# Interleaving of the routing-and-dispatch generators with the attention loop

A Trainium2 kernel in Tile, reviewed for correctness before it was run.

## The reference

~~~python
import numpy as np
import jax
import jax.numpy as jnp
def _softmax(x, axis=-1):
    return jax.nn.softmax(x, axis=axis)
def _gelu(x):
    return jax.nn.gelu(x, approximate=True)
def _silu(x):
    return jax.nn.silu(x)
def _sigmoid(x):
    return jax.nn.sigmoid(x)
def _layernorm(x, axis=-1, eps=1e-05):
    m = jnp.mean(x, axis=axis, keepdims=True)
    v = jnp.var(x, axis=axis, keepdims=True)
    return (x - m) / jnp.sqrt(v + eps)
def _scatter_add(tgt, idx, src, axis=0):
    return tgt.at[idx].add(src)
def _segment_sum(src, seg, n):
    return jax.ops.segment_sum(src, seg, n)
kernel_name = 'mk_xattn_ffn_d1_seqx_r4_61b588'
def setup_inputs(seed: int=0):
    np.random.seed(seed)
    _w = jnp.asarray
    def _rec_inputs():
        import jax
        import jax.numpy as jnp
        _rk = jax.random.key(seed)
        x = 0.0002279 + 0.9999 * jax.random.normal(jax.random.fold_in(_rk, 1), (4, 1024, 256), jnp.float32)
        _lenS = 1024 - jax.random.randint(jax.random.fold_in(_rk, 7), (4,), 0, max(1, 1024 // 4) + 1, jnp.int32)
        _lenS2 = 77 - jax.random.randint(jax.random.fold_in(_rk, 8), (4,), 0, max(1, 77 // 4) + 1, jnp.int32)
        _ctx_1024P = jax.random.normal(jax.random.fold_in(_rk, 11), (4, 16, 256), jnp.float32)
        _ctx_1024c = jax.random.dirichlet(jax.random.fold_in(_rk, 511), 0.3 * jnp.ones((16,), jnp.float32), (4, 77))
        _ctx_1024t = jnp.einsum('bsk,bkd->bsd', _ctx_1024c, _ctx_1024P)
        _ctx_1024t = _ctx_1024t * jax.lax.rsqrt(jnp.mean(jnp.square(_ctx_1024t)) + 1e-12) * 0.953939
        ctx_1024 = -0.000392918 + 0.999932 * (_ctx_1024t + 0.3 * jax.random.normal(jax.random.fold_in(_rk, 611), (4, 77, 256), jnp.float32))
        fside_Bx16_0 = 0.119436 + 0.907674 * jax.random.normal(jax.random.fold_in(_rk, 12), (4, 16), jnp.float32)
        return (x, ctx_1024, fside_Bx16_0)
    x, ctx_1024, fside_Bx16_0 = _rec_inputs()
    def _L0_xattn_setup():
        import jax, jax.numpy as jnp
        import numpy as np
        DIM = 256
        HEADS = 16
        DIM_HEAD = 64
        INNER = HEADS * DIM_HEAD
        EPS = 1e-05
        def layernorm(x, w, b):
            mu = jnp.mean(x, axis=-1, keepdims=True)
            var = jnp.mean(jnp.square(x - mu), axis=-1, keepdims=True)
            return (x - mu) * jax.lax.rsqrt(var + EPS) * w + b
        key = jax.random.key(seed)
        ks = jax.random.split(key, 9)
        b, n1, n2 = (4, 1024, 64)
        x = jax.random.normal(ks[0], (b, n1, DIM), dtype=jnp.float32)
        latents = jax.random.normal(ks[1], (b, n2, DIM), dtype=jnp.float32)
        shift = jax.random.normal(ks[2], (b, HEADS), dtype=jnp.float32)
        scale = jax.random.normal(ks[3], (b, HEADS), dtype=jnp.float32)
        s = 1.0 / np.sqrt(DIM)
        Wq = jax.random.normal(ks[4], (DIM, INNER), dtype=jnp.float32) * s
        Wkv = jax.random.normal(ks[5], (DIM, 2 * INNER), dtype=jnp.float32) * s
        Wout = jax.random.normal(ks[6], (INNER, DIM), dtype=jnp.float32) * (1.0 / np.sqrt(INNER))
        ln1_w = jnp.ones((DIM,), jnp.float32)
        ln1_b = jnp.zeros((DIM,), jnp.float32)
        ln2_w = jnp.ones((DIM,), jnp.float32)
        ln2_b = jnp.zeros((DIM,), jnp.float32)
        return {'x': x, 'latents': latents, 'shift': shift, 'scale': scale, 'ln1_w': ln1_w, 'ln1_b': ln1_b, 'ln2_w': ln2_w, 'ln2_b': ln2_b, 'Wq': Wq, 'Wkv': Wkv, 'Wout': Wout}
    _L0_xattn_all = _L0_xattn_setup()
    _L0_xattn_in = {k: v for k, v in _L0_xattn_all.items() if k in ('ln1_w', 'ln1_b', 'ln2_w', 'ln2_b', 'Wq', 'Wkv', 'Wout')}
    del _L0_xattn_all
    def _L0_ffn_setup():
        import jax, jax.numpy as jnp
        import numpy as np
        NUM_EXPERTS_TOTAL = 9
        TOP_K = 2
        key = jax.random.key(seed)
        k0, k1, k2, k3, k4 = jax.random.split(key, 5)
        B, S, H, I = (2, 512, 256, 704)
        E = NUM_EXPERTS_TOTAL
        x = jax.random.normal(k0, (B, S, H), dtype=jnp.float32)
        Wr = jax.random.normal(k1, (H, E), dtype=jnp.float32) * 0.02
        Wg = jax.random.normal(k2, (E, H, I), dtype=jnp.float32) * 0.02
        Wu = jax.random.normal(k3, (E, H, I), dtype=jnp.float32) * 0.02
        Wd = jax.random.normal(k4, (E, I, H), dtype=jnp.float32) * 0.02
        return {'x': x, 'Wr': Wr, 'Wg': Wg, 'Wu': Wu, 'Wd': Wd}
    _L0_ffn_all = _L0_ffn_setup()
    _L0_ffn_in = {k: v for k, v in _L0_ffn_all.items() if k in ('Wr', 'Wg', 'Wu', 'Wd')}
    del _L0_ffn_all
    return {'x': x, 'ctx_1024': ctx_1024, 'fside_Bx16_0': fside_Bx16_0, 'L0_xattn_ln1_w': _L0_xattn_in['ln1_w'], 'L0_xattn_ln1_b': _L0_xattn_in['ln1_b'], 'L0_xattn_ln2_w': _L0_xattn_in['ln2_w'], 'L0_xattn_ln2_b': _L0_xattn_in['ln2_b'], 'L0_xattn_Wq': _L0_xattn_in['Wq'], 'L0_xattn_Wkv': _L0_xattn_in['Wkv'], 'L0_xattn_Wout': _L0_xattn_in['Wout'], 'L0_ffn_Wr': _L0_ffn_in['Wr'], 'L0_ffn_Wg': _L0_ffn_in['Wg'], 'L0_ffn_Wu': _L0_ffn_in['Wu'], 'L0_ffn_Wd': _L0_ffn_in['Wd']}
def reference(x, ctx_1024, fside_Bx16_0, L0_xattn_ln1_w, L0_xattn_ln1_b, L0_xattn_ln2_w, L0_xattn_ln2_b, L0_xattn_Wq, L0_xattn_Wkv, L0_xattn_Wout, L0_ffn_Wr, L0_ffn_Wg, L0_ffn_Wu, L0_ffn_Wd):
    import jax
    import jax.numpy as jnp
    def _L0_xattn_ref(x, latents, shift, scale, ln1_w, ln1_b, ln2_w, ln2_b, Wq, Wkv, Wout):
        import jax, jax.numpy as jnp
        import numpy as np
        DIM = 256
        HEADS = 16
        DIM_HEAD = 64
        INNER = HEADS * DIM_HEAD
        EPS = 1e-05
        def layernorm(x, w, b):
            mu = jnp.mean(x, axis=-1, keepdims=True)
            var = jnp.mean(jnp.square(x - mu), axis=-1, keepdims=True)
            return (x - mu) * jax.lax.rsqrt(var + EPS) * w + b
        b = x.shape[0]
        xn = layernorm(x, ln1_w, ln1_b)
        ln = layernorm(latents, ln2_w, ln2_b)
        q = ln @ Wq
        kv = xn @ Wkv
        k, v = jnp.split(kv, 2, axis=-1)
        q = q.reshape(b, -1, HEADS, DIM_HEAD)
        k = k.reshape(b, -1, HEADS, DIM_HEAD)
        v = v.reshape(b, -1, HEADS, DIM_HEAD)
        q = q * (1.0 + scale[:, None, :, None]) + shift[:, None, :, None]
        attn_scale = DIM_HEAD ** (-0.5)
        qk = jnp.einsum('bihd,bjhd->bhij', q.astype(jnp.float32), k.astype(jnp.float32)) * attn_scale
        attn = jax.nn.softmax(qk, axis=-1).astype(v.dtype)
        out = jnp.einsum('bhij,bjhd->bihd', attn, v)
        out = out.reshape(b, -1, INNER)
        return out @ Wout
    def _L0_ffn_ref(x, Wr, Wg, Wu, Wd):
        import jax, jax.numpy as jnp
        import numpy as np
        NUM_EXPERTS_TOTAL = 9
        TOP_K = 2
        B, S, H = x.shape
        E = NUM_EXPERTS_TOTAL
        T = B * S
        logits = jnp.einsum('bsh,he->bse', x, Wr)
        probs = jax.nn.softmax(logits, axis=-1)
        topk_w, topk_idx = jax.lax.top_k(probs, TOP_K)
        topk_w = topk_w / jnp.sum(topk_w, axis=-1, keepdims=True)
        xf = x.reshape(T, H)
        wf = topk_w.reshape(T, TOP_K)
        idxf = topk_idx.reshape(T, TOP_K)
        cw = jnp.zeros((T, E), dtype=x.dtype).at[jnp.arange(T)[:, None], idxf].add(wf)
        gate = jax.nn.silu(jnp.einsum('th,ehi->tei', xf, Wg))
        hidden = gate * jnp.einsum('th,ehi->tei', xf, Wu)
        out = jnp.einsum('tei,eih,te->th', hidden, Wd, cw)
        return out.reshape(B, S, H)
    x = x + _L0_xattn_ref(ctx_1024, _layernorm(x, axis=-1), fside_Bx16_0, fside_Bx16_0, L0_xattn_ln1_w, L0_xattn_ln1_b, L0_xattn_ln2_w, L0_xattn_ln2_b, L0_xattn_Wq, L0_xattn_Wkv, L0_xattn_Wout)
    x = x + _L0_ffn_ref(_layernorm(x, axis=-1), L0_ffn_Wr, L0_ffn_Wg, L0_ffn_Wu, L0_ffn_Wd)
    return x
_drawn_inputs = setup_inputs
def setup_inputs(seed=0):
    import zlib
    import numpy as np
    out = dict(_drawn_inputs(seed))
    spreads = {'L0_xattn_ln1_w': (1.0, 0.2),
     'L0_xattn_ln1_b': (0.0, 0.1),
     'L0_xattn_ln2_w': (1.0, 0.2),
     'L0_xattn_ln2_b': (0.0, 0.282)}
    factors = {'L0_ffn_Wr': 3.867, 'L0_ffn_Wg': 3.44, 'L0_ffn_Wu': 3.399, 'L0_ffn_Wd': 3.408}
    for name, (base, spread) in spreads.items():
        noise = np.random.default_rng([zlib.crc32(name.encode()), seed]).standard_normal(out[name].shape)
        drawn = base * np.exp(spread * noise) if base else spread * noise
        out[name] = jnp.asarray(drawn.astype(out[name].dtype))
    for name, factor in factors.items():
        out[name] = (out[name] * factor).astype(out[name].dtype)
    return out
~~~

## The kernel before

This version deadlocked:

~~~text
DeadlockException: Deadlock detected!
Tile x5_3929 (needed by I-3930, InstDMACopy from kernel.py::384) is waiting for a slot of tag 'x' of pool 'io' (bufs=3); all of that tag's slots are held by x2_1871, x3_2574, x4_3285.
Tile c3_0_4669 (needed by I-4670, InstDMACopy from kernel.py::366) is waiting for a slot of tag 'c0' of pool 'apool' (bufs=1); all of that tag's slots are held by c2_0_3320.
Tile c3_1_4676 (needed by I-4677, InstDMACopy from kernel.py::366) is waiting for a slot of tag 'c1' of pool 'apool' (bufs=1); all of that tag's slots are held by c2_1_3327.
Tile c3_2_4683 (needed by I-4684, InstDMACopy from kernel.py::366) is waiting for a slot of tag 'c2' of pool 'apool' (bufs=1); all of that tag's slots are held by c2_2_3334.
Tile xs2_0_2_4194 (needed by I-4195, InstActivation from kernel.py::500) is waiting for a slot of tag 'xs' of pool 'zp' (bufs=2); all of that tag's slots are held by xs2_0_0_4028, xs2_0_1_4042.
Tile kl3_0_4665 (needed by I-4666, InstDMACopy from kernel.py::362) is waiting for a slot of tag 'kl0' of pool 'apool' (bufs=1); all of that tag's slots are held by kl2_0_3316.
Tile kl3_1_4672 (needed by I-4673, InstDMACopy from kernel.py::362) is waiting for a slot of tag 'kl1' of pool 'apool' (bufs=1); all of that tag's slots are held by kl2_1_3323.
Tile kl3_2_4679 (needed by I-4680, InstDMACopy from kernel.py::362) is waiting for a slot of tag 'kl2' of pool 'apool' (bufs=1); all of that tag's slots are held by kl2_2_3330.
[cut]
~~~

~~~python
from contextlib import ExitStack, nullcontext
import concourse.bass as bass
import concourse.tile as tile
from concourse import mybir
from concourse.masks import make_identity
from concourse._compat import with_exitstack
F32 = mybir.dt.float32
F32R = mybir.dt.float32r
F16 = mybir.dt.float16
I32 = mybir.dt.int32
AF = mybir.ActivationFunctionType
ALU = mybir.AluOpType
AX = mybir.AxisListType
PSUM = bass.MemoryType.PSUM
P = 128
EPS = 1e-5
XS = 10
WS = 13
@with_exitstack
def kernel_body(
    ctx: ExitStack,
    tc: tile.TileContext,
    x: bass.AP,
    ctx_in: bass.AP,
    fside: bass.AP,
    ln1_w: bass.AP,
    ln1_b: bass.AP,
    ln2_w: bass.AP,
    ln2_b: bass.AP,
    wq: bass.AP,
    wkv: bass.AP,
    wout: bass.AP,
    wr: bass.AP,
    wg: bass.AP,
    wu: bass.AP,
    wd: bass.AP,
    out: bass.AP,
):
    nc = tc.nc
    V, S, G, T = nc.vector, nc.scalar, nc.gpsimd, nc.tensor
    B, N, D = x.shape
    J = ctx_in.shape[1]
    H = fside.shape[1]
    INNER = wq.shape[1]
    DH = INNER // H
    E, _, FF = wg.shape
    C = D // P
    NP = H // 2
    TB = 512
    NS = TB // P
    NB = B * N // TB
    BPB = N // TB
    TOK = B * N
    HJ = H * J
    NV = -(-HJ // P)
    VT = HJ - (NV - 1) * P
    NF = FF // P
    FT = FF - NF * P
    assert FT == 64 and DH == 64 and C == 2 and NB * NS * P == TOK
    ATT_SCALE = DH**-0.5
    HG = ((0, 6), (6, 12), (12, 16))
    FP = ((0, 256), (256, 512), (512, FF))
    NBLK = -(-(2 * TOK + E * (P - 1)) // P)
    ROW = D + E + 1
    x_v = x.flatten_outer_dims().rearrange("(b p s) d -> b p s d", p=P, s=NS)
    out_f = out.flatten_outer_dims()
    out_v = out_f.rearrange("(b p s) d -> b p s d", p=P, s=NS)
    kd = [nc.dram_tensor(f"kd{b}", (P, C, HJ), F32).ap() for b in range(B)]
    vd = [nc.dram_tensor(f"vd{b}", (HJ, D), F32).ap() for b in range(B)]
    cd = nc.dram_tensor("cd", (2, B, HJ), F32).ap()
    xg = nc.dram_tensor("xg", (E * TOK, ROW), F32).ap()
    const = ctx.enter_context(tc.tile_pool(name="const", bufs=1))
    wpool = ctx.enter_context(tc.tile_pool(name="wpool", bufs=1))
    stage = ExitStack()
    wst = stage.enter_context(tc.tile_pool(name="wst", bufs=2))
    ident = const.tile([P, P], F32, name="ident")
    make_identity(nc, ident)
    ident16 = const.tile([P, P], F16, name="ident16")
    V.tensor_copy(ident16, ident)
    ones16 = const.tile([P, P], F16, name="ones16")
    V.memset(ones16, 1.0)
    ones32 = const.tile([P, P], F32, name="ones32")
    V.memset(ones32, 1.0)
    tri16 = const.tile([P, P], F16, name="tri16")
    G.affine_select(
        out=tri16, in_=ones16, pattern=[[1, P]], compare_op=ALU.is_gt, fill=0.0, base=0,
        channel_multiplier=-1,
    )
    onesr = const.tile([2, P], F32R, name="onesr")
    V.tensor_copy(onesr, ones32[:2])
    pcol = const.tile([P, 1], F32, name="pcol")
    G.iota(pcol, pattern=[[0, 1]], base=0, channel_multiplier=1, allow_small_or_imprecise_dtypes=True)
    tokf = const.tile([P, NB * NS], F32, name="tokf")
    G.iota(
        tokf, pattern=[[TB, NB], [1, NS]], base=0, channel_multiplier=NS,
        allow_small_or_imprecise_dtypes=True,
    )
    rank = const.tile([P, E], F32, name="rank")
    enum = const.tile([P, E], F32, name="enum")
    eoff = const.tile([P, E], F32, name="eoff")
    for e in range(E):
        V.memset(rank[:, e : e + 1], float(E - e))
        V.memset(enum[:, e : e + 1], float(e))
        V.memset(eoff[:, e : e + 1], float(e * TOK))
    wr_sb = const.tile([P, C, E], F32, name="wr_sb")
    lnwb = const.tile([P, 8], F32, name="lnwb")
    mcum = const.tile([P, E], F16, name="mcum")
    V.memset(mcum, 0.0)
    wmax = const.tile([P, 3 * E], F32, name="wmax")
    wmax2 = const.tile([P, 3 * E], F32, name="wmax2")
    wscl = const.tile([P, 3 * E], F32, name="wscl")
    winv = const.tile([P, 3 * E], F32, name="winv")
    wgu = wpool.tile([P, E, C, 2, 2 * FF], F16, name="wgu")
    def wgu_at(c, k, g, part):
        lo, hi = FP[k]
        n = hi - lo
        at = 4 * lo + part * 2 * n + g * n
        return c * 4 * FF + at, n
    def rsqrt(pool, v, k, name, n=P):
        t = pool.tile([P, k], F32, tag="rs_t", name=f"rst_{name}")
        r = pool.tile([P, k], F32, tag="rs_r", name=f"rsr_{name}")
        V.tensor_scalar(t[:n].bitcast(I32), v[:n].bitcast(I32), 1, None, ALU.logical_shift_right)
        V.tensor_scalar(
            r[:n].bitcast(I32), t[:n].bitcast(I32), -1.0, float(0x5F3759DF), ALU.mult, ALU.add
        )
        for _ in range(3):
            V.tensor_tensor(t[:n], r[:n], r[:n], ALU.mult)
            V.scalar_tensor_tensor(t[:n], t[:n], -0.5, v[:n], ALU.mult, ALU.mult)
            V.scalar_tensor_tensor(r[:n], t[:n], 1.5, r[:n], ALU.add, ALU.mult)
        return r
    with ExitStack() as su:
        sst = su.enter_context(tc.tile_pool(name="sst", bufs=2))
        s1 = su.enter_context(tc.tile_pool(name="s1", bufs=1))
        ps = su.enter_context(tc.tile_pool(name="ps_set", bufs=7, space=PSUM))
        def pst(name):
            return ps.tile([P, TB], F32, tag="p", name=name)
        kT = s1.tile([P, NP, B, J], F32, name="kT")
        vT = s1.tile([P, NP, B * J], F32, name="vT")
        wqT = s1.tile([P, NP, D], F32, name="wqT")
        wo_sb = s1.tile([P, NP, D], F32, name="wo_sb")
        sc8 = s1.tile([P, NP, B], F32, name="sc8")
        cf = s1.tile([P, NP, B], F32, name="cf")
        hsel = s1.tile([P, NP, H], F32, name="hsel")
        with tc.tile_pool(name="s2", bufs=1) as s2:
            cx = s2.tile([P, B, D], F32, name="cx")
            kC = s2.tile([P, NP, B, J], F32, name="kC")
            wq_sb = s2.tile([P, C, INNER], F32, name="wq_sb")
            nc.sync.dma_start(out=cx[:J], in_=ctx_in.rearrange("b j d -> j b d"))
            lnrow = s2.tile([8, P], F32, name="lnrow")
            for i, t in enumerate((ln1_w, ln1_b, ln2_w, ln2_b)):
                nc.sync.dma_start(out=lnrow[C * i : C * i + C, :], in_=t.rearrange("(c p) -> c p", p=P))
            wkv_sb = s2.tile([P, C, 2 * INNER], F32, name="wkv_sb")
            wkv_v = wkv.rearrange("(c p) f -> p c f", p=P)
            nc.sync.dma_start(out=wkv_sb[:, :, 0:INNER], in_=wkv_v[:, :, 0:INNER])
            nc.sync.dma_start(out=wq_sb, in_=wq.rearrange("(c p) f -> p c f", p=P))
            fs = s2.tile([P, B, NP, 2], F32, name="fs")
            nc.sync.dma_start(
                out=fs.rearrange("p b n t -> p (b n t)"),
                in_=fside.rearrange("b h -> (b h)").partition_broadcast(P),
            )
            nc.sync.dma_start(out=wkv_sb[:, :, INNER:], in_=wkv_v[:, :, INNER:])
            nc.sync.dma_start(out=wo_sb, in_=wout.rearrange("(n p) d -> p n d", p=P))
            nc.sync.dma_start(out=wr_sb, in_=wr.rearrange("(c p) e -> p c e", p=P))
            zrow = s2.tile([P, ROW], F32, name="zrow")
            V.memset(zrow, 0.0)
            nc.sync.dma_start(
                out=xg.rearrange("(e r) w -> r e w", r=TOK)[0:P],
                in_=zrow.unsqueeze(1).to_broadcast([P, E, ROW]),
            )
            pl = pst("pl")
            T.transpose(pl[:, 0:8], lnrow, ident[:8, :8])
            V.tensor_copy(lnwb, pl[:, 0:8])
            sh8 = s2.tile([P, NP, B], F32, name="sh8")
            for t in range(2):
                half = slice(64 * t, 64 * t + 64)
                V.tensor_scalar_mul(
                    sh8[half], fs[half, :, :, t].rearrange("p b n -> p n b"), ATT_SCALE
                )
            V.tensor_scalar_add(sc8, sh8, ATT_SCALE)
            G.memset(hsel, 0.0)
            for n in range(NP):
                for t in range(2):
                    G.memset(hsel[64 * t : 64 * t + 64, n, 2 * n + t : 2 * n + t + 1], 1.0)
            st = s2.tile([P, B, 6], F32, name="cst")
            mv = s2.tile([P, B, 2], F32, name="cmv")
            for b in range(B):
                V.bn_stats(st[:J, b, :], cx[:J, b, :])
                V.bn_aggr(mv[:J, b, :], st[:J, b, :])
            ve = s2.tile([P, B], F32, name="cve")
            V.tensor_scalar_add(ve[:J], mv[:J, :, 1], EPS)
            r = rsqrt(s2, ve, B, "c", J)
            for b in range(B):
                V.tensor_scalar(
                    cx[:J, b, :], cx[:J, b, :], mv[:J, b, 0:1], r[:J, b : b + 1],
                    ALU.subtract, ALU.mult,
                )
            cT = s2.tile([P, C, B * J], F32, name="cT")
            for c in range(C):
                pt = pst(f"pct{c}")
                for b in range(B):
                    T.transpose(
                        pt[:, b * J : (b + 1) * J], cx[:J, b, c * P : (c + 1) * P], ident[:J, :J]
                    )
                S.activation(
                    cT[:, c, :], pt[:, : B * J], AF.Identity,
                    bias=lnwb[:, C + c : C + c + 1], scale=lnwb[:, c : c + 1],
                )
            pb = pst("pb")
            for n in range(NP):
                for c in range(C):
                    T.matmul(
                        pb[:, n : n + 1], wq_sb[:, c, n * P : (n + 1) * P],
                        lnwb[:, 3 * C + c : 3 * C + c + 1], start=(c == 0), stop=(c == C - 1),
                    )
            qb = s2.tile([P, NP], F32, name="qb")
            V.tensor_copy(qb, pb[:, :NP])
            V.tensor_tensor(cf, sc8, qb.unsqueeze(2).to_broadcast([P, NP, B]), ALU.mult)
            V.tensor_tensor(cf, cf, sh8, ALU.add)
            for n in range(NP):
                pk = pst(f"pk{n}")
                for c in range(C):
                    T.matmul(
                        pk[:, : B * J], wkv_sb[:, c, n * P : (n + 1) * P], cT[:, c, :],
                        start=(c == 0), stop=(c == C - 1),
                    )
                pk3 = pk[:, : B * J].rearrange("p (b j) -> p b j", b=B)
                wide = [P, B, J]
                V.tensor_tensor(kT[:, n], pk3, sc8[:, n, :].unsqueeze(2).to_broadcast(wide), ALU.mult)
                V.tensor_tensor(kC[:, n], pk3, cf[:, n, :].unsqueeze(2).to_broadcast(wide), ALU.mult)
            for n in range(NP):
                pw = pst(f"pw{n}")
                for c in range(C):
                    T.transpose(pw[:, c * P : (c + 1) * P], wq_sb[:, c, n * P : (n + 1) * P], ident)
                S.copy(wqT[:, n, :], pw[:, :D])
            for n in range(NP):
                pv = pst(f"pv{n}")
                for c in range(C):
                    T.matmul(
                        pv[:, : B * J], wkv_sb[:, c, INNER + n * P : INNER + (n + 1) * P], cT[:, c, :],
                        start=(c == 0), stop=(c == C - 1),
                    )
                S.copy(vT[:, n, :], pv[:, : B * J])
            pc = pst("pc")
            for n in range(NP):
                T.matmul(
                    pc[:H, : B * J], hsel[:, n, :], kC[:, n].rearrange("p b j -> p (b j)"),
                    start=(n == 0), stop=(n == NP - 1),
                )
            chi = s2.tile([H, B * J], F32R, name="chi")
            clo = s2.tile([H, B * J], F32R, name="clo")
            S.copy(chi, pc[:H, : B * J])
            V.tensor_tensor(clo, pc[:H, : B * J], chi, ALU.subtract)
            for i, t in enumerate((chi, clo)):
                nc.sync.dma_start(
                    out=cd[i].rearrange("b (h j) -> h b j", h=H),
                    in_=t.bitcast(F32).rearrange("h (b j) -> h b j", b=B),
                )
        with tc.tile_pool(name="s3", bufs=1) as s3:
            for c in range(C):
                ks = s3.tile([P, B, HJ], F32, tag="ks", bufs=2, name=f"ks{c}")
                w2 = lnwb[:, 2 * C + c : 2 * C + c + 1]
                for h in range(H):
                    rows = slice((h % 2) * DH, (h % 2) * DH + DH)
                    pk = pst(f"pkk{c}_{h}")
                    T.matmul(
                        pk[:, : B * J], wqT[rows, h // 2, c * P : (c + 1) * P],
                        kT[rows, h // 2].rearrange("p b j -> p (b j)"), start=True, stop=True,
                    )
                    pk3 = pk[:, : B * J].rearrange("p (b j) -> p b j", b=B)
                    cols = slice(h * J, (h + 1) * J)
                    if h % 2:
                        V.tensor_scalar_mul(ks[:, :, cols], pk3, w2)
                    else:
                        S.activation(ks[:, :, cols], pk3, AF.Copy, scale=w2)
                for b in range(B):
                    nc.sync.dma_start(out=kd[b][:, c, :], in_=ks[:, b, :])
        with tc.tile_pool(name="s4", bufs=2) as s4:
            for g in range(-(-B * J // P)):
                r0, r1 = g * P, min((g + 1) * P, B * J)
                m = r1 - r0
                vs = s4.tile([P, H, D], F32, tag="vs", name=f"vs{g}")
                for h in range(H):
                    rows = slice((h % 2) * DH, (h % 2) * DH + DH)
                    pv = pst(f"pvv{g}_{h}")
                    T.matmul(
                        pv[:m, :D], vT[rows, h // 2, r0:r1], wo_sb[rows, h // 2, :],
                        start=True, stop=True,
                    )
                    if h % 2:
                        V.tensor_copy(vs[:m, h, :], pv[:m, :D])
                    else:
                        S.copy(vs[:m, h, :], pv[:m, :D])
                for b in range(B):
                    a, z = max(r0, b * J), min(r1, (b + 1) * J)
                    if a < z:
                        nc.sync.dma_start(
                            out=vd[b].rearrange("(h j) d -> j h d", h=H)[a - b * J : z - b * J],
                            in_=vs[a - r0 : z - r0],
                        )
        for e in range(E):
            for g, w in enumerate((wg, wu, wd)):
                wv = w[e].rearrange("a b -> (a b)").rearrange("(p c f) -> p c f", p=P, c=C)
                for c, m in enumerate((wmax, wmax2)):
                    t = wst.tile([P, FF], F32, tag="wst", name=f"wm{e}_{g}_{c}")
                    nc.sync.dma_start(out=t, in_=wv[:, c])
                    V.tensor_reduce(
                        m[:, g * E + e : g * E + e + 1], t, AX.X, ALU.max,
                        apply_absolute_value=True,
                    )
        V.tensor_tensor(wmax, wmax, wmax2, ALU.max)
        pm = pst("pm")
        T.transpose(pm[: 3 * E, :P], wmax, ident)
        mrow = sst.tile([3 * E, 1], F32, name="mrow")
        V.tensor_reduce(mrow, pm[: 3 * E, :P], AX.X, ALU.max)
        V.tensor_scalar_max(mrow, mrow, float(2.0**-100))
        mdiag = sst.tile([3 * E, 3 * E], F32, name="mdiag")
        V.tensor_scalar_mul(mdiag, ident[: 3 * E, : 3 * E], mrow)
        T.matmul(pm[:, P : P + 3 * E], ones32[: 3 * E, :], mdiag, start=True, stop=True)
        V.tensor_copy(wmax, pm[:, P : P + 3 * E])
        wi = wmax.bitcast(I32)
        V.tensor_scalar(wi, wi, 0x7F800000, None, ALU.bitwise_and)
        V.tensor_scalar(
            wscl.bitcast(I32), wi, -1.0, float((254 + WS) << 23), ALU.mult, ALU.add
        )
        V.tensor_scalar(
            winv.bitcast(I32), wscl.bitcast(I32), -1.0, float(254 << 23), ALU.mult, ALU.add
        )
    def prepare_gate_up(e, g):
        w = (wg, wu)[g]
        scl = wscl[:, g * E + e : g * E + e + 1]
        flat = wgu[:, e].rearrange("p c h f -> p (c h f)")
        for c in range(C):
            t = wst.tile([P, FF], F32, tag="wst", name=f"wgu{e}_{g}_{c}")
            nc.sync.dma_start(out=t, in_=w[e, c * P : (c + 1) * P, :])
            for k in range(3):
                lo, hi = FP[k]
                a, n = wgu_at(c, k, g, 0)
                z, _ = wgu_at(c, k, g, 1)
                S.activation(flat[:, a : a + n], t[:, lo:hi], AF.Copy, scale=scl)
                V.scalar_tensor_tensor(
                    flat[:, z : z + n], t[:, lo:hi], scl, flat[:, a : a + n],
                    ALU.mult, ALU.subtract,
                )
    att = ExitStack()
    apool = att.enter_context(tc.tile_pool(name="apool", bufs=1))
    io = att.enter_context(tc.tile_pool(name="io", bufs=2))
    zp = att.enter_context(tc.tile_pool(name="zp", bufs=2))
    ep = att.enter_context(tc.tile_pool(name="ep", bufs=2))
    tp = att.enter_context(tc.tile_pool(name="tp", bufs=3))
    stat = att.enter_context(tc.tile_pool(name="stat", bufs=3))
    ps_s = att.enter_context(tc.tile_pool(name="ps_s", bufs=3, space=PSUM))
    ps_t = att.enter_context(tc.tile_pool(name="ps_t", bufs=2, space=PSUM))
    ps_o = att.enter_context(tc.tile_pool(name="ps_o", bufs=1, space=PSUM))
    ps_m = att.enter_context(tc.tile_pool(name="ps_m", bufs=2, space=PSUM))
    def load_keys(b):
        ks = []
        for g, (h0, h1) in enumerate(HG):
            cols = slice(h0 * J, h1 * J)
            n = (h1 - h0) * J
            kh = apool.tile([P, C, n], F32R, tag=f"kh{g}", name=f"kh{b}_{g}")
            kl = apool.tile([P, C, n], F32R, tag=f"kl{g}", name=f"kl{b}_{g}")
            nc.sync.dma_start(out=kl.bitcast(F32), in_=kd[b][:, :, cols])
            S.copy(kh, kl.bitcast(F32))
            V.tensor_tensor(kl, kl.bitcast(F32), kh, ALU.subtract)
            ct = apool.tile([2, n], F32R, tag=f"c{g}", name=f"c{b}_{g}")
            nc.sync.dma_start(out=ct.bitcast(F32), in_=cd[:, b, cols])
            ks.append((kh, kl, ct))
        return ks
    def load_values(b):
        vh = apool.tile([P, NV, D], F32R, tag="vh", name=f"vh{b}")
        vl = apool.tile([P, NV, D], F32R, tag="vl", name=f"vl{b}")
        nc.sync.dma_start(
            out=vl[:, : NV - 1].bitcast(F32),
            in_=vd[b][: (NV - 1) * P].rearrange("(n p) d -> p n d", p=P),
        )
        nc.sync.dma_start(out=vl[:VT, NV - 1].bitcast(F32), in_=vd[b][(NV - 1) * P :])
        for m, a, z in ((P, 0, 5), (P, 5, NV - 1), (VT, NV - 1, NV)):
            raw = vl[:m, a:z].bitcast(F32)
            S.copy(vh[:m, a:z], raw)
            G.tensor_tensor(vl[:m, a:z], raw, vh[:m, a:z], ALU.subtract)
        return vh, vl
    def load_block(b):
        xt = io.tile([P, NS, D], F32, tag="x", bufs=3, name=f"x{b}")
        nc.sync.dma_start(out=xt, in_=x_v[b])
        st = stat.tile([P, NS, 6], F32, tag="bn", name=f"bn{b}")
        mv = stat.tile([P, NS, 2], F32, tag="mv", name=f"mv{b}")
        for s in range(NS):
            V.bn_stats(st[:, s, :], xt[:, s, :])
            V.bn_aggr(mv[:, s, :], st[:, s, :])
        ve = stat.tile([P, NS], F32, tag="ve", name=f"ve{b}")
        V.tensor_scalar(ve, mv[:, :, 1], 1.0 + EPS, EPS * EPS, ALU.mult, ALU.add)
        r = rsqrt(stat, ve, NS, f"a{b}")
        sc = stat.tile([P, NS, 2], F32, tag="sc", name=f"sc{b}")
        V.tensor_copy(sc[:, :, 0], r)
        V.scalar_tensor_tensor(sc[:, :, 1], mv[:, :, 0], -1.0, r, ALU.mult, ALU.mult)
        return xt, sc
    def queries(b, s, blk):
        xt, sc = blk
        nm = f"{b}_{s}"
        z = zp.tile([P, D], F32, tag="z", bufs=1, name=f"z{nm}")
        S.activation(z, xt[:, s, :], AF.Identity, bias=sc[:, s, 1:2], scale=sc[:, s, 0:1])
        pz = ps_m.tile([P, TB], F32, tag="m", name=f"pz{nm}")
        for c in range(C):
            T.transpose(pz[:, c * P : (c + 1) * P], z[:, c * P : (c + 1) * P], ident)
        zh = zp.tile([P, D], F32R, tag="zh", name=f"zh{nm}")
        zl = zp.tile([P, D], F32R, tag="zl", name=f"zl{nm}")
        S.copy(zh, pz[:, :D])
        V.tensor_tensor(zl, pz[:, :D], zh, ALU.subtract)
        return zh, zl
    def scores(b, s, zhl, ks):
        zh, zl = zhl
        nm = f"{b}_{s}"
        ex = ep.tile([P, HJ], F32, tag="ex", name=f"ex{nm}")
        mx = stat.tile([P, H], F32, tag="mx", name=f"mx{nm}")
        sm = stat.tile([P, H], F32, tag="sm", name=f"sm{nm}")
        rs = stat.tile([P, H], F32, tag="rs", name=f"rs{nm}")
        for g, (h0, h1) in enumerate(HG):
            n = (h1 - h0) * J
            kh, kl, ct = ks[g]
            pg = ps_s.tile([P, TB], F32, tag="s", name=f"ps{nm}_{g}")
            T.matmul(pg[:, :n], onesr, ct, start=True, stop=False)
            for c in range(C):
                cc = slice(c * P, (c + 1) * P)
                T.matmul(pg[:, :n], zh[:, cc], kh[:, c, :], start=False, stop=False)
                T.matmul(pg[:, :n], zh[:, cc], kl[:, c, :], start=False, stop=False)
                T.matmul(pg[:, :n], zl[:, cc], kh[:, c, :], start=False, stop=(c == C - 1))
            V.tensor_reduce(
                mx[:, h0:h1], pg[:, :n].rearrange("p (h j) -> p h j", j=J), AX.X, ALU.max,
                negate=True,
            )
            for h in range(h0, h1):
                S.activation(
                    ex[:, h * J : (h + 1) * J], pg[:, (h - h0) * J : (h - h0 + 1) * J], AF.Exp,
                    bias=mx[:, h : h + 1], accum_out=sm[:, h : h + 1],
                )
            V.reciprocal(rs[:, h0:h1], sm[:, h0:h1])
            ex3 = ex[:, h0 * J : h1 * J].rearrange("p (h j) -> p h j", j=J)
            G.tensor_tensor(
                ex3, ex3, rs[:, h0:h1].unsqueeze(2).to_broadcast([P, h1 - h0, J]), ALU.mult
            )
        return ex
    def values(b, s, ex, v, blk):
        xt, _ = blk
        nm = f"{b}_{s}"
        vh, vl = v
        po = ps_o.tile([P, D], F32, tag="o", name=f"po{nm}")
        halves = []
        for q in range(0, NV, 4):
            k = min(4, NV - q)
            ah = tp.tile([P, 4, P], F32R, tag="ah", name=f"ah{nm}_{q}")
            al = tp.tile([P, 4, P], F32R, tag="al", name=f"al{nm}_{q}")
            pt = ps_t.tile([P, 4, P], F32, tag="t", name=f"pt{nm}_{q}")
            for i in range(k):
                j = q + i
                m = P if j < NV - 1 else VT
                T.transpose(pt[:m, i, :], ex[:, j * P : j * P + m], ident)
            parts = [(P, slice(0, k))]
            if q + k == NV and VT < P:
                parts = [(P, slice(0, k - 1)), (VT, slice(k - 1, k))]
            for m, a in parts:
                S.copy(ah[:m, a], pt[:m, a])
                V.tensor_tensor(al[:m, a], pt[:m, a], ah[:m, a], ALU.subtract)
            halves.append((ah, al))
        for j in range(NV):
            m = P if j < NV - 1 else VT
            ah, al = halves[j // 4]
            T.matmul(po, ah[:m, j % 4], vh[:m, j, :], start=(j == 0), stop=False)
            T.matmul(po, ah[:m, j % 4], vl[:m, j, :], start=False, stop=False)
            T.matmul(po, al[:m, j % 4], vh[:m, j, :], start=False, stop=(j == NV - 1))
        V.tensor_tensor(xt[:, s, :], po, xt[:, s, :], ALU.add)
    def first(p, k, name):
        V.tensor_tensor(p, p, rank.unsqueeze(1).to_broadcast([P, k, E]), ALU.mult)
        top = stat.tile([P, k], F32, tag="top", name=f"top{name}")
        V.tensor_reduce(top, p, AX.X, ALU.max)
        V.tensor_tensor(p, p, top.unsqueeze(2).to_broadcast([P, k, E]), ALU.is_equal)
    def dispatch(b, s0, k, x1):
        nm = f"{b}_{s0}"
        wide = [P, k, E]
        def small(name, shape=(P, k), dt=F32):
            return stat.tile(list(shape), dt, tag=f"r_{name}", bufs=2, name=f"r_{name}{nm}")
        def over(t):
            return t.unsqueeze(2).to_broadcast(wide)
        st, mv, ve = small("st", (P, k, 6)), small("mv2", (P, k, 2)), small("ve2")
        for i in range(k):
            V.bn_stats(st[:, i, :], x1[:, s0 + i, :])
            V.bn_aggr(mv[:, i, :], st[:, i, :])
        V.tensor_scalar_add(ve, mv[:, :, 1], EPS)
        r = rsqrt(stat, ve, k, f"f{nm}")
        sc, bi = small("sc2"), small("bi2")
        V.tensor_scalar_mul(sc, r, float(2**XS))
        V.scalar_tensor_tensor(bi, mv[:, :, 0], -1.0, sc, ALU.mult, ALU.mult)
        yield
        rows = []
        lgs = small("lgs", wide)
        for i in range(k):
            if i == 2:
                yield
            s = s0 + i
            xs = zp.tile([P, D], F32, tag="xs", name=f"xs{nm}_{i}")
            S.activation(xs, x1[:, s, :], AF.Identity, bias=bi[:, i : i + 1], scale=sc[:, i : i + 1])
            row = tp.tile([P, ROW], F32, tag="row", bufs=6, name=f"row{nm}_{i}")
            r16 = row[:, :D].bitcast(F16)
            S.copy(r16[:, :D], xs)
            G.tensor_tensor(r16[:, D:], xs, r16[:, :D], ALU.subtract)
            V.tensor_copy(row[:, ROW - 1 :], tokf[:, b * NS + s : b * NS + s + 1])
            rows.append(row)
            px = ps_m.tile([P, TB], F32, tag="m", name=f"px{nm}_{i}")
            for c in range(C):
                T.transpose(px[:, c * P : (c + 1) * P], xs[:, c * P : (c + 1) * P], ident)
            xT = zp.tile([P, D], F32, tag="xT", name=f"xT{nm}_{i}")
            S.copy(xT, px[:, :D])
            for c in range(C):
                T.matmul(
                    px[:, D : D + E], xT[:, c * P : (c + 1) * P], wr_sb[:, c, :],
                    start=(c == 0), stop=(c == C - 1),
                )
            V.tensor_copy(lgs[:, i, :], px[:, D : D + E])
        yield
        lg = lgs
        mx, pb = small("mx"), small("pb", wide)
        V.tensor_reduce(mx, lg, AX.X, ALU.max)
        V.tensor_tensor(pb, lg, over(mx), ALU.subtract)
        S.activation(pb, pb, AF.Exp, scale=float(2.0**-XS))
        sm, rs = small("sm"), small("rs")
        V.tensor_reduce(sm, pb, AX.X, ALU.add)
        V.reciprocal(rs, sm)
        V.tensor_tensor(pb, pb, over(rs), ALU.mult)
        m1, o1 = small("m1"), small("o1", wide)
        V.tensor_reduce(m1, pb, AX.X, ALU.max)
        V.tensor_tensor(o1, pb, over(m1), ALU.is_equal)
        first(o1, k, f"{nm}a")
        rest = small("rest", wide)
        V.scalar_tensor_tensor(rest, o1, -2.0, pb, ALU.mult, ALU.add)
        m2, o2 = small("m2"), small("o2", wide)
        V.tensor_reduce(m2, rest, AX.X, ALU.max)
        V.tensor_tensor(o2, rest, over(m2), ALU.is_equal)
        first(o2, k, f"{nm}b")
        hot, cum = small("hot", wide, F16), small("cum", (P, k, E), F16)
        V.tensor_tensor(hot, o1, o2, ALU.add)
        V.tensor_copy(cum[:, 0, :], mcum)
        for i in range(1, k):
            V.tensor_tensor(cum[:, i, :], cum[:, i - 1, :], hot[:, i - 1, :], ALU.add)
        V.tensor_tensor(mcum, cum[:, k - 1, :], hot[:, k - 1, :], ALU.add)
        pp = ps_m.tile([P, TB], F32, tag="m", name=f"pp{nm}")
        flat = "p s e -> p (s e)"
        T.matmul(pp[:, : k * E], tri16, hot.rearrange(flat), start=True, stop=False)
        T.matmul(pp[:, : k * E], ones16, cum.rearrange(flat), start=False, stop=True)
        place = small("place", wide)
        V.tensor_tensor(
            place, pp[:, : k * E].rearrange("p (s e) -> p s e", s=k),
            eoff.unsqueeze(1).to_broadcast(wide), ALU.add,
        )
        at, ati = small("at", (P, 2, k)), small("ati", (P, 2, k), I32)
        tmp = small("tmp", wide)
        for i, o in enumerate((o1, o2)):
            V.tensor_tensor(tmp, o, place, ALU.mult)
            V.tensor_reduce(at[:, i, :], tmp, AX.X, ALU.add)
        V.tensor_copy(ati, at)
        if b == 0 and s0 == 0:
            cand = small("cand", (P, E))
            V.tensor_scalar(cand, hot[:, 0, :], -1.0, 1.0, ALU.mult, ALU.add)
            V.tensor_scalar_mul(cand, cand, tokf[:, 0:1])
            pq = ps_m.tile([P, TB], F32, tag="m", name="pcand")
            T.transpose(pq[:E, :P], cand, ident)
            cmax = small("cmax", (E, 1))
            V.tensor_reduce(cmax, pq[:E, :P], AX.X, ALU.max)
            crow = small("crow", (E, P))
            V.tensor_copy(crow, cmax.to_broadcast([E, P]))
            nc.sync.dma_start(
                out=xg.rearrange("(e r) w -> e r w", r=TOK)[:, 0:P, ROW - 1 :].rearrange("e r w -> e (r w)"),
                in_=crow,
            )
        both, rb = small("both"), small("rb")
        V.tensor_tensor(o1, o1, o2, ALU.add)
        V.tensor_tensor(o1, o1, pb, ALU.mult)
        V.tensor_tensor(both, m1, m2, ALU.add)
        V.reciprocal(rb, both)
        for i in range(k):
            if i:
                yield
            V.tensor_scalar_mul(rows[i][:, D : D + E], o1[:, i, :], rb[:, i : i + 1])
            for c in range(2):
                G.indirect_dma_start(
                    out=xg, out_offset=bass.IndirectOffsetOnAxis(ap=ati[:, c, i : i + 1], axis=0),
                    in_=rows[i], in_offset=None, bounds_check=E * TOK - 1, oob_is_err=True,
                )
    keys, vals = load_keys(0), load_values(0)
    blk = load_block(0)
    zhl = queries(0, 0, blk)
    late = None
    subs = [(b, s) for b in range(NB) for s in range(NS)]
    prep = [(e, g) for e in range(E) for g in range(2)]
    steps = []
    def advance():
        if steps and next(steps[0], steps) is steps:
            steps.pop(0)
    def finish(late):
        values(*late)
        b, s, _, _, (x1, _) = late
        if s == NS - 1:
            nc.sync.dma_start(out=out_v[b], in_=x1)
        if b < NB - 1:
            if s == NS - 1:
                steps.append(dispatch(b, 0, NS, x1))
        elif s:
            a, k = ((0, 2), (2, 1), (3, 1))[s - 1]
            steps.append(dispatch(b, a, k, x1))
    for i, (b, s) in enumerate(subs):
        fresh = s == 0 and b % BPB == 0 and i > 0
        if fresh:
            finish(late)
            late = None
            vals = load_values(b // BPB)
        ex = scores(b, s, zhl, keys)
        cur = (b, s, ex, vals, blk)
        if i + 1 < len(subs):
            b2, s2 = subs[i + 1]
            if s2 == 0:
                blk = load_block(b2)
                if b2 % BPB == 0:
                    keys = load_keys(b2 // BPB)
            zhl = queries(b2, s2, blk)
        if late is not None:
            finish(late)
        advance()
        if b == NB - 1:
            advance()
            advance()
        if i >= 6 and prep and (i % 3 or i % 2):
            prepare_gate_up(*prep.pop(0))
        late = cur
    finish(late)
    while steps:
        advance()
    while prep:
        prepare_gate_up(*prep.pop(0))
    att.close()
    stage.close()
    epool = ctx.enter_context(tc.tile_pool(name="epool", bufs=1))
    wsd = ctx.enter_context(tc.tile_pool(name="wsd", bufs=2))
    xp = ctx.enter_context(tc.tile_pool(name="xp", bufs=3))
    hp = ctx.enter_context(tc.tile_pool(name="hp", bufs=2))
    htp = ctx.enter_context(tc.tile_pool(name="htp", bufs=3))
    yp = ctx.enter_context(tc.tile_pool(name="yp", bufs=3))
    ps_g = ctx.enter_context(tc.tile_pool(name="ps_g", bufs=4, space=PSUM))
    ps_h = ctx.enter_context(tc.tile_pool(name="ps_h", bufs=2, space=PSUM))
    ps_x = ctx.enter_context(tc.tile_pool(name="ps_x", bufs=1, space=PSUM))
    ps_d = ctx.enter_context(tc.tile_pool(name="ps_d", bufs=1, space=PSUM))
    plan = ExitStack()
    pp_ = plan.enter_context(tc.tile_pool(name="plan", bufs=1))
    def ptile(name, shape, dt=F32):
        return pp_.tile(list(shape), dt, name=name)
    NQ = 6
    pn = ps_x.tile([P, TB], F32, tag="x", name="pn")
    T.matmul(pn[:, :E], ones16, mcum, start=True, stop=True)
    cnt = ptile("cnt", (P, E))
    V.tensor_copy(cnt, pn[:, :E])
    nbi, nbf = ptile("nbi", (P, E), I32), ptile("nbf", (P, E))
    V.tensor_scalar_add(nbf, cnt, float(P - 1))
    V.tensor_copy(nbi, nbf)
    V.tensor_scalar(nbi, nbi, 7, None, ALU.logical_shift_right)
    V.tensor_copy(nbf, nbi)
    ca, cb = ptile("ca", (P, E)), ptile("cb", (P, E))
    V.tensor_copy(ca, nbf)
    src, dst = ca, cb
    for d in (1, 2, 4, 8):
        V.tensor_copy(dst[:, :d], src[:, :d])
        V.tensor_tensor(dst[:, d:], src[:, d:], src[:, : E - d], ALU.add)
        src, dst = dst, src
    ends, begs = src, ptile("begs", (P, E))
    V.tensor_tensor(begs, ends, nbf, ALU.subtract)
    own, t1 = ptile("own", (P, E)), ptile("t1", (P, E))
    V.tensor_scalar(t1, begs, pcol, None, ALU.is_le)
    V.scalar_tensor_tensor(own, ends, pcol, t1, ALU.is_gt, ALU.mult)
    q = ptile("q", (P, NQ))
    def pick(dst, table, name):
        t = ptile(f"pk_{name}", (P, E))
        V.tensor_tensor(t, own, table, ALU.mult)
        V.tensor_reduce(dst, t, AX.X, ALU.add)
    lead, most = ptile("lead", (P, E)), ptile("most", (P, E))
    V.tensor_scalar(lead, begs, pcol, float(-P), ALU.subtract, ALU.mult)
    V.tensor_scalar(most, cnt, float(-P), 0.0, ALU.add, ALU.max)
    V.tensor_tensor(most, lead, most, ALU.min)
    V.tensor_tensor(lead, lead, most, ALU.subtract)
    V.tensor_tensor(most, most, eoff, ALU.add)
    pick(q[:, 0:1], enum, "e")
    pick(q[:, 1:2], most, "m")
    pick(q[:, 2:3], lead, "l")
    pick(q[:, 3:4], winv[:, 0:E], "g")
    pick(q[:, 4:5], wscl[:, 0:E], "u")
    ihd = ptile("ihd", (P, E))
    V.tensor_tensor(ihd, winv[:, 0:E], winv[:, E : 2 * E], ALU.mult)
    V.tensor_scalar_mul(ihd, ihd, float(2.0 ** (3 + 2 * WS)))
    V.tensor_tensor(ihd, ihd, winv[:, 2 * E :], ALU.mult)
    pick(q[:, 5:6], ihd, "d")
    qd = ptile("qd", (P, NQ, NBLK))
    for i in range(NQ):
        V.tensor_scalar_mul(qd[:, i, :], ident[:, :NBLK], q[:, i : i + 1])
    pq = ps_d.tile([P, TB], F32, tag="d", name="pq")
    T.matmul(pq[:, : NQ * NBLK], ones32, qd.rearrange("p a b -> p (a b)"), start=True, stop=True)
    tab = epool.tile([P, NQ, NBLK], F32, name="tab")
    V.tensor_copy(tab, pq[:, : NQ * NBLK].rearrange("p (a b) -> p a b", a=NQ))
    tabi = epool.tile([P, 2, NBLK], I32, name="tabi")
    V.tensor_copy(tabi, tab[:, 0:2, :])
    V.tensor_scalar_mul(tab[:, 3, :], tab[:, 3, :], float(2.0**-XS))
    V.tensor_scalar_mul(tab[:, 4, :], tab[:, 4, :], float(2.0 ** (-3 - XS - 2 * WS)))
    own_w = epool.tile([P, NBLK, E], F32, name="own_w")
    V.tensor_scalar(tab[:, 2, :], tab[:, 2, :], pcol, None, ALU.is_le)
    V.tensor_tensor(tab[:, 2, :], tab[:, 2, :], tab[:, 5, :], ALU.mult)
    V.tensor_tensor(
        own_w, tab[:, 0, :].unsqueeze(2).to_broadcast([P, NBLK, E]),
        enum.unsqueeze(1).to_broadcast([P, NBLK, E]), ALU.is_equal,
    )
    V.tensor_tensor(
        own_w, own_w, tab[:, 2, :].unsqueeze(2).to_broadcast([P, NBLK, E]), ALU.mult
    )
    plan.close()
    wdt = epool.tile([P, E, NF + 1, 2 * D], F16, name="wdt")
    G.memset(wdt[64:P, :, NF, D:], 0.0)
    for e in range(E):
        t = wsd.tile([P, NF + 1, D], F32, tag="wst", name=f"wd{e}")
        nc.sync.dma_start(out=t[:, :NF], in_=wd[e, : NF * P].rearrange("(f p) d -> p f d", p=P))
        for h in range(2):
            nc.sync.dma_start(out=t[h * FT : (h + 1) * FT, NF], in_=wd[e, NF * P :])
        scl = wscl[:, 2 * E + e : 2 * E + e + 1]
        S.activation(wdt[:, e, :, :D], t, AF.Copy, scale=scl)
        V.scalar_tensor_tensor(
            wdt[:, e, :NF, D:], t[:, :NF], scl, wdt[:, e, :NF, :D], ALU.mult, ALU.subtract
        )
        V.scalar_tensor_tensor(
            wdt[:FT, e, NF, D:], t[:FT, NF], scl[:FT], wdt[:FT, e, NF, :D], ALU.mult, ALU.subtract
        )
    wgu_f = wgu.rearrange("p e c h f -> p e (c h f)")
    last_load, last_mm = [None], [None]
    def behind(ins):
        return nullcontext() if ins is None else tc.issue_after(getattr(ins, "ins", ins))
    def fetch(b):
        with behind(last_load[0]):
            first_row = nc.sync.value_load(tabi[0:1, 1, b : b + 1], min_val=0, max_val=E * TOK - P)
        row = xp.tile([P, ROW], F32, tag="row", name=f"row{b}")
        last_load[0] = nc.sync.dma_start(out=row, in_=xg[bass.ds(first_row, P), :])
        idx = xp.tile([P, 1], I32, tag="idx", bufs=6, name=f"idx{b}")
        V.tensor_copy(idx, row[:, ROW - 1 :])
        cwt = xp.tile([P, E], F32, tag="cwt", name=f"cwt{b}")
        wt = xp.tile([P, 1], F32, tag="wt", bufs=6, name=f"wt{b}")
        V.tensor_tensor(cwt, row[:, D : D + E], own_w[:, b, :], ALU.mult)
        V.tensor_reduce(wt, cwt, AX.X, ALU.add)
        px = ps_x.tile([P, 2 * C, P], F16, tag="x", name=f"px{b}")
        r16 = row[:, :D].bitcast(F16)
        for i in range(2 * C):
            T.transpose(px[:, i, :], r16[:, i * P : (i + 1) * P], ident16)
        xT = xp.tile([P, 2 * C, P], F16, tag="xT", name=f"xT{b}")
        V.tensor_copy(xT, px)
        with behind(last_mm[0]):
            ev = T.value_load(tabi[0:1, 0, b : b + 1], min_val=0, max_val=E - 1)
        return xT, ev, idx, wt
    def gate_up(b, fx, h, k):
        xT, ev, _, _ = fx
        lo, hi = FP[k]
        n = hi - lo
        pg = ps_g.tile([P, TB], F32, tag="g", name=f"pg{b}_{k}")
        for c in range(C):
            a0, _ = wgu_at(c, k, 0, 0)
            wh = wgu_f[:, bass.ds(ev, 1), a0 : a0 + 2 * n]
            wl = wgu_f[:, bass.ds(ev, 1), a0 + 2 * n : a0 + 4 * n]
            T.matmul(pg[:, : 2 * n], xT[:, c, :], wh, start=(c == 0), stop=False)
            T.matmul(pg[:, : 2 * n], xT[:, c, :], wl, start=False, stop=False)
            last_mm[0] = T.matmul(
                pg[:, : 2 * n], xT[:, C + c, :], wh, start=False, stop=(c == C - 1)
            )
        sl = hp.tile([P, 256], F32, tag="sl", name=f"sl{b}_{k}")
        S.activation(sl[:, :n], pg[:, :n], AF.Silu, scale=tab[:, 3, b : b + 1])
        V.scalar_tensor_tensor(
            h[:, lo:hi], pg[:, n : 2 * n], tab[:, 4, b : b + 1], sl[:, :n], ALU.mult, ALU.mult
        )
        if hi == FF:
            G.tensor_copy(h[:, FF : FF + FT], h[:, FF - FT : FF])
    def turn(b, h):
        hh = htp.tile([P, NF + 1, P], F16, tag="hh", name=f"hh{b}")
        hl = htp.tile([P, NF, P], F16, tag="hl", name=f"hl{b}")
        for q0, k in ((0, 4), (4, 2)):
            pt = ps_h.tile([P, 4, P], F32, tag="h", name=f"ph{b}_{q0}")
            for i in range(k):
                T.transpose(pt[:, i, :], h[:, (q0 + i) * P : (q0 + i + 1) * P], ident)
            S.copy(hh[:, q0 : q0 + k], pt[:, :k])
            w = min(k, NF - q0)
            V.tensor_tensor(hl[:, q0 : q0 + w], pt[:, :w], hh[:, q0 : q0 + w], ALU.subtract)
            if w < k:
                V.tensor_tensor(hh[FT:, NF], pt[FT:, k - 1], hh[FT:, NF], ALU.subtract)
        return hh, hl
    def down(b, fx, hhl):
        _, ev, idx, wt = fx
        hh, hl = hhl
        pd = ps_d.tile([P, D], F32, tag="d", name=f"pd{b}")
        for f in range(NF):
            w = wdt[:, bass.ds(ev, 1), f, :]
            T.matmul(pd, hh[:, f], w[:, :, :D], start=(f == 0), stop=False)
            T.matmul(pd, hh[:, f], w[:, :, D:], start=False, stop=False)
            T.matmul(pd, hl[:, f], w[:, :, :D], start=False, stop=False)
        w = wdt[:, bass.ds(ev, 1), NF, :]
        T.matmul(pd, hh[:, NF], w[:, :, :D], start=False, stop=False)
        T.matmul(pd, hh[:, NF], w[:, :, D:], start=False, stop=True)
        y = yp.tile([P, D], F32, tag="y", name=f"y{b}")
        S.activation(y, pd, AF.Copy, scale=wt)
        G.indirect_dma_start(
            out=out_f, out_offset=bass.IndirectOffsetOnAxis(ap=idx, axis=0), in_=y, in_offset=None,
            bounds_check=TOK - 1, oob_is_err=True, compute_op=ALU.add,
        )
    nxt = fetch(0)
    old = None
    for b in range(NBLK):
        fx = nxt
        h = hp.tile([P, (NF + 1) * P], F32, tag="h", name=f"h{b}")
        gate_up(b, fx, h, 0)
        if b + 1 < NBLK:
            nxt = fetch(b + 1)
        if old is not None:
            hhl = turn(old[0], old[2])
        gate_up(b, fx, h, 1)
        gate_up(b, fx, h, 2)
        if old is not None:
            down(old[0], old[1], hhl)
        old = (b, fx, h)
    hhl = turn(old[0], old[2])
    down(old[0], old[1], hhl)
_INS = [
    "x", "ctx_1024", "fside_Bx16_0",
    "L0_xattn_ln1_w", "L0_xattn_ln1_b", "L0_xattn_ln2_w", "L0_xattn_ln2_b",
    "L0_xattn_Wq", "L0_xattn_Wkv", "L0_xattn_Wout",
    "L0_ffn_Wr", "L0_ffn_Wg", "L0_ffn_Wu", "L0_ffn_Wd",
]
_OUTS = [((4, 1024, 256), "float32")]
def kernel(**inputs):
    import numpy as _np
    import concourse.bacc as _bacc
    import concourse.tile as _tile
    from concourse import mybir as _mybir
    from concourse.bass_utils import run_bass_kernel_spmd as _run
    nc = _bacc.Bacc("TRN2", target_bir_lowering=False, num_devices=1)
    arrays, args = {}, []
    for name in _INS:
        a = _np.ascontiguousarray(inputs[name])
        arrays[f"in_{name}_dram"] = a
        args.append(nc.dram_tensor(f"in_{name}_dram", a.shape, _mybir.dt.from_np(a.dtype), kind="ExternalInput").ap())
    for i, (shape, dtype) in enumerate(_OUTS):
        dt = _mybir.dt.from_np(_np.dtype(dtype))
        args.append(nc.dram_tensor(f"out_{i}_dram", shape, dt, kind="ExternalOutput").ap())
    with _tile.TileContext(nc) as tc:
        kernel_body(tc, *args)
    r = _run(nc, [arrays], core_ids=[0])
    got = tuple(r.results[0][f"out_{i}_dram"] for i in range(len(_OUTS)))
    return got[0]
~~~

## The change

The routing of each 512-token block is written as a generator, so that its layernorm, router, placement and scatter work can be spread over the attention sub-blocks that follow. `advance()` now moves every open generator forward by one step per call and drops the finished ones. A block's routing therefore starts as soon as its attention ends, so its `x` buffer is released early enough for later blocks to load.

~~~diff
--- before.py
+++ after.py
@@ -591,10 +591,9 @@
     subs = [(b, s) for b in range(NB) for s in range(NS)]
     prep = [(e, g) for e in range(E) for g in range(2)]
     steps = []
     def advance():
-        if steps and next(steps[0], steps) is steps:
-            steps.pop(0)
+        steps[:] = [t for t in steps if next(t, steps) is not steps]
     def finish(late):
         values(*late)
         b, s, _, _, (x1, _) = late
         if s == NS - 1:
~~~

## The check

The check is the build for the chip, then a run in the instruction-level simulator with its race detector on. The run must end, and the outputs must be finite and agree with the reference within bounds. The ways it can end:

A. it passes
B. a data race: two accesses to the same memory (SBUF, PSUM or DRAM) that nothing orders, a PSUM bank conflict among them
C. a semaphore race: a wait that different increments can meet, or an increment or clear that is not ordered with a wait and can change what the wait sees
D. deadlock or hang: instructions wait on each other for ever, whether the build finds the cycle, the simulator stops, or the run times out
E. NaN or inf turns up in an output or on the way
F. wrong values: finite, but they differ from the reference by more than the check allows
G. a read of memory that was never written or still holds another tile's data, or an access out of bounds
H. the build refuses the kernel: no space, an operand or instruction that the hardware rules do not allow, or a check of the builder such as low-precision accumulation
I. the chip stops the program with an error

## The review, before the run

**Helper.** A bare `yield` returns None and exhaustion returns the default `steps`. `[t for t in steps if next(t, steps) is not steps]` therefore keeps exactly the unfinished generators. The slice assignment keeps the list's identity, and nothing appends to it during the comprehension.

**Old cycle.** `dispatch` with k=4 has six yields and needs seven calls, but a block spans only four sub-blocks. With one generator served at a time, block 2's last x reads fell at i=19 and 20, while `load_block(5)` is traced at i=19 ahead of them. `pz` of block 5 also precedes block 2's `px` in tag `m`, which closed the loop.

**Tag `x`, bufs=3.** `dispatch(b)` is appended at i=4b+4, and its third call, which last reads `x1`, comes at i=4b+6. `x{b+3}` is first written at i=4b+11 and `x{b+2}` at i=4b+7. At most two x tiles are live in code order.

**Tag `row`, bufs=6.** Two generators overlap at i=4b+8 to 4b+10, and the older is served first.
- At 4b+9 it scatters row 2, and then the newer one writes two rows, so three are live.
- At 4b+10 the older scatters row 3 and the newer reaches four.
- At i=28, with three calls, `dispatch(5)` takes steps 5 to 7 and `dispatch(6)` steps 1 to 3; the peak is again four.

**`r_*` tags, bufs=2.** `o1`, `rb` and `ati` live from step 4 to step 7. `dispatch(b)` ends at 4b+10 and the next starts step 4 at 4b+11. At the end, `dispatch(6)` finishes at the first advance of i=30, and `dispatch(7,0)` reaches routing at the third. It finishes at the first advance of i=31, and `dispatch(7,2)` routes at the third.

**Other tags.** `xs`, `xT`, `m`, `top`, `rs_t` and `rs_r` are consumed where they are made. `ex` and `zh`/`zl` peak at two. Keys reload after the last `scores` that reads them, and values after `finish(late)`. Every tag fits in code order, so the earliest unscheduled instruction can always get its slot.

**Order of shared state.** `mcum` is read and updated only in the routing step, and those steps still run in creation order. The last block's pieces (0,2), (2,1), (3,1) each read only slices whose `values` are already traced. `crow` is written to `xg` before the first scatter, and later `xg` writes keep their order. The final `while steps` empties the list before `mcum` is summed and `att.close()` runs.

**Uninitialised reads.** Each scattered row has its fp16 halves, nine weights and token id written. Windows stay within an expert's count, or within the first 128 rows, which are zeroed and given a candidate token. Blocks past the plan read row 0 with weight 0.

**Scatter uniqueness.** The Trainium skill page "DMA: Bandwidth & Descriptors" says that a destination repeated in one accumulating DMA keeps only one addend. Real rows in a window are distinct tokens. Repeated padding indices add zero to a token not routed to that expert, so no real addend is lost.

**Space.** PSUM is 3+2+1+2 banks in attention and 4+2+1+1 afterwards, eight each time. Attention SBUF comes to about 212,000 bytes per partition. The skill page "SBUF — State Buffer" gives about 208 KiB (212,992 bytes) usable, which is close. No tile size changed, and the earlier build had already given out slots in these pools.

**Numerics.** Arithmetic and position order are untouched. The folded double layernorm `v*(1+EPS)+EPS²`, the bias term through `hsel`, and the power-of-two scales all cancel correctly. `xs` at 2^10 stays near 5,000, and scaled weights stay below 16,384, both inside fp16.

**Least trusted place.** The overlap of two generators at i=28 to 31, where three advances run per trip, is the likeliest place for a slot or ordering fault. The counts above close it.

A 0.87, B 0.02, C 0.01, D 0.04, E 0.01, F 0.03, G 0.01, H 0.01, I 0.00.

Forecast: A.

## The result

The version passed the check.

## Why

The two versions differ only in `advance()`. The earlier one deadlocked and this one passed, so the pass rests on when the `dispatch` steps are traced.

**How the earlier cycle closed.** A `dispatch` with k=4 has six yields and takes seven calls, while a block has four sub-blocks. Served one at a time, `dispatch(0)` took trips 4 to 10, `dispatch(1)` took 11 to 17, and `dispatch(2)` began at 18.
- Its second call, which writes `xs2_0_0` and `xs2_0_1`, fell on trip 19. Its third, which writes `xs2_0_2`, fell on trip 20.
- `load_block(5)` is traced on trip 19 before `advance()`. In code order `x5` therefore stands after `x2`, `x3` and `x4` and ahead of the last reads of `x2`.

The tool text agrees: `x5_3929` waits for slots "held by x2_1871, x3_2574, x4_3285", and `xs2_0_2_4194`, later in code, waits on `xs2_0_0_4028, xs2_0_1_4042`. The join between the two is read from the code. The `xs` tiles are released after transposes into `px`, tag `m`. `pz` of block 5 has the same tag and is traced earlier, so it must be written first, and it needs `x5`. The message is cut and does not print that link.

**Tag `x` now.** For b up to 4, here and in the next two counts, `dispatch(b)` is appended on trip 4b+4 and makes its third call, with the last read of `x1`, on trip 4b+6. `x{b+2}` is loaded on 4b+7 and `x{b+3}` on 4b+11. Two tiles at most are live in code order, against `bufs=3`.

**Tag `row`.** The older generator stands first in `steps`. On trip 4b+9 it scatters row 2 before the newer one writes two rows, which leaves three live. On 4b+10 the count reaches four of `bufs=6`.

**Routing tiles.** `o1`, `rb` and `ati` live from 4b+7 to 4b+10, and the next block's are written on 4b+11. The tags have `bufs=2`.

**The last block.** Three advances per trip finish `dispatch(5)` on trip 28 and `dispatch(6)` on the first advance of trip 30. `dispatch(7,0)` routes on the third advance of that trip. `dispatch(7,2)` routes on the third advance of trip 31, and the last piece follows the loop.

**Shared state.** `V.tensor_copy(cum[:, 0, :], mcum)` and the update of `mcum` lie in one uninterrupted call, so positions stay unique when generators overlap. `crow` is written in `dispatch(0,0)` ahead of that block's first scatter. No other block scatters earlier in code, so no token id is overwritten.

**The sentinel.** `next(t, steps) is not steps` separates a bare `yield` (None) from exhaustion. With `next(t, None) is not None`, each generator would be dropped at its first yield. No row would be scattered and the FFN term would be lost (not run).

**Not settled.** Whether the old `advance()` with a fourth `x` buffer would build was not run. The result gives no measured error or speed, and it does not show how near the attention pools come to the SBUF limit, only that the build accepts them.

## On a chip

The simulator pass gives no chip timing and does not show how the chip treats repeated row indices in the accumulating scatter into `out_f`. The Trainium skill, page "DMA: Bandwidth & Descriptors", says only one addend lands for an index repeated within one DMA. By the code, the only index a window repeats is that of its padding rows, a token not routed to that expert, so every occurrence of it in that DMA carries weight zero and no real addend should be lost, but no chip run is shown.

## The review in hindsight

The forecast was right. The deciding step was to count the seven calls of `dispatch` against four trips per block, place the third call on 4b+6 and `load_block(b+3)` on 4b+11, and then apply the same code-order count to the other tags. It also found the old cycle through tag `m`, which the cut tool text does not show.

Two small flaws remain. "Every tag fits in code order" was written without counting `ah` and `al`, which each use three tiles at once against `bufs=3`, since `NV` is 10 and the loop steps by 4. That fits exactly, and the change does not touch it. The statement that `zh`/`zl` "peak at two" is too high. In code order `scores` finishes with one pair before `queries` makes the next, so one is live. Neither bears on the result.

## What to carry to other kernels

When work is split into generators that advance once per loop trip, compare the calls each one needs with the trips between new ones. If one queue is served head first and a generator needs more calls than that, its last reads drift later each time. Once a buffer is requested ahead of such reads in code order while all of its tag's slots are held by tiles still to be read, the build can deadlock, as it does when those reads wait, through another tag, on work that needs that buffer. When generators are allowed to overlap, recount every tag they share in code order, and check that state carried between them is read and updated within one uninterrupted step.
